# A change to a kernel

A Trainium2 kernel in raw Bass. Each change is traced through the code before it is run; then its result is given, and at the end why.

## The inputs

From the reference program:

~~~python
kernel_name = 'mk_recurrent_d1_jaxref_r4_507147'
_drawn_inputs = setup_inputs
def setup_inputs(seed: int=0):
    np.random.seed(seed)
    _w = jnp.asarray
    def _L0_attn_setup():
        import jax, jax.numpy as jnp
        import numpy as np
        import math
        NUM_RFS = 256
        DIM = 256
        OUT_DIM = 256
        B, S = (4, 512)
        def _rfs(xw, ab, AB, gs):
            dot_products = jnp.einsum('...d,rd->...r', xw, ab[:, None] * gs)
            correction = (0.5 * jnp.sum(xw * xw, axis=-1))[..., None] * (ab * ab)
            return 1.0 / math.sqrt(NUM_RFS) * AB * jnp.exp(dot_products - correction)
        key = jax.random.key(seed)
        k1, k2, k3, k4 = jax.random.split(key, 4)
        x = jax.random.normal(k1, (B, S, DIM), dtype=jnp.float32) * 0.03
        input_weights = jax.random.normal(k2, (OUT_DIM, DIM), dtype=jnp.float32) * 0.03
        xis = jax.random.uniform(k3, (NUM_RFS,), dtype=jnp.float32) * 0.5
        proj_matrix = jax.random.normal(k4, (NUM_RFS, DIM), dtype=jnp.float32)
        return {'x': x, 'input_weights': input_weights, 'xis': xis, 'proj_matrix': proj_matrix}
    _L0_attn_in = _L0_attn_setup()
    def _L0_ffn_setup():
        import jax, jax.numpy as jnp
        import numpy as np
        D_IN, D_HID = (256, 1024)
        def _ternary(key, shape):
            return jax.random.randint(key, shape, -1, 2).astype(jnp.float32)
        def _tlin(x, w, s):
            return jnp.einsum('bsi,oi->bso', x, w) * s
        key = jax.random.key(seed)
        ks = jax.random.split(key, 12)
        inv = lambda fan: 1.0 / np.sqrt(fan).astype(np.float32)
        return {'x': jax.random.normal(ks[0], (4, 512, D_IN), dtype=jnp.float32), 'w1_w': _ternary(ks[1], (D_HID, D_IN)), 'w1_s': jax.random.uniform(ks[2], (D_HID,), dtype=jnp.float32) * inv(D_IN), 'w2_w': _ternary(ks[3], (D_HID, D_IN)), 'w2_s': jax.random.uniform(ks[4], (D_HID,), dtype=jnp.float32) * inv(D_IN), 'h1_w': _ternary(ks[5], (D_HID, D_HID)), 'h1_s': jax.random.uniform(ks[6], (D_HID,), dtype=jnp.float32) * inv(D_HID), 'h2_w': _ternary(ks[7], (D_HID, D_HID)), 'h2_s': jax.random.uniform(ks[8], (D_HID,), dtype=jnp.float32) * inv(D_HID), 'w3_w': _ternary(ks[9], (D_IN, D_HID)), 'w3_s': jax.random.uniform(ks[10], (D_IN,), dtype=jnp.float32) * inv(D_HID)}
    _L0_ffn_in = _L0_ffn_setup()
    _d = {'L0_attn_x': _L0_attn_in['x'], 'L0_attn_input_weights': _L0_attn_in['input_weights'], 'L0_attn_xis': _L0_attn_in['xis'], 'L0_attn_proj_matrix': _L0_attn_in['proj_matrix'], 'L0_ffn_w1_w': _L0_ffn_in['w1_w'], 'L0_ffn_w1_s': _L0_ffn_in['w1_s'], 'L0_ffn_w2_w': _L0_ffn_in['w2_w'], 'L0_ffn_w2_s': _L0_ffn_in['w2_s'], 'L0_ffn_h1_w': _L0_ffn_in['h1_w'], 'L0_ffn_h1_s': _L0_ffn_in['h1_s'], 'L0_ffn_h2_w': _L0_ffn_in['h2_w'], 'L0_ffn_h2_s': _L0_ffn_in['h2_s'], 'L0_ffn_w3_w': _L0_ffn_in['w3_w'], 'L0_ffn_w3_s': _L0_ffn_in['w3_s']}
    _x0 = _d['L0_attn_x']
    _d['L0_attn_x'] = jax.random.normal(jax.random.fold_in(jax.random.key(seed), 1), (8, 1024, 256), dtype=_x0.dtype)
    del _x0
    return _d
def setup_inputs(seed=0):
    import zlib
    import numpy as np
    out = dict(_drawn_inputs(seed))
    spreads = {}
    factors = {}
    for name, (base, spread) in spreads.items():
        noise = np.random.default_rng([zlib.crc32(name.encode()), seed]).standard_normal(out[name].shape)
        drawn = base * np.exp(spread * noise) if base else spread * noise
        out[name] = jnp.asarray(drawn.astype(out[name].dtype))
    for name, factor in factors.items():
        out[name] = (out[name] * factor).astype(out[name].dtype)
    return out
~~~

## The kernel

This version passes the check below. Parts that the changes do not touch are left out, as marked.

~~~python
from contextlib import ExitStack
import concourse.bass as bass
from concourse import mybir
P = 128
D = 256
H = 1024
R = 256
T = 512
NB = T // P
KD = D // P
KH = H // P
Q = KH // 2
# ... lines 13 to 23 left out
NW = len(FAST)
# ... lines 25 to 29 left out
LOOKS_A_TILE = 7
WARM = 14
POWER_X = 2.0 ** 18
# ... lines 33 to 48 left out
TURNS = [("step", 0), ("round", 0), ("round", 1), ("round", 2), ("step", 1), ("round", 3), ("round", 4), ("mix", 0), ("round", 5),
# ... lines 50 to 58 left out
    def wait_ge(self, sem, value):
        if self.seen.get(id(sem), 0) < value:
            self.seen[id(sem)] = value
            self.engine.wait_ge(sem, value)
# ... lines 63 to 74 left out
def build(nc, x, win, proj, cols_in, w3s_in, wT, out):
    NH = x.shape[0] // T
    NT = NH // 2
    END = NT - 1
    with ExitStack() as ctx:
# ... lines 80 to 95 left out
        st = sb("st", [P, 2 * NB, 6])
        mv = sb("mv", [P, 2 * NB, 2])
# ... lines 98 to 102 left out
        with ExitStack() as first:
            def sf(name, shape, dt=F32):
                return first.enter_context(nc.sbuf_tensor(name, shape, dt))
            with ExitStack() as before_f:
                early = before_f.enter_context(nc.sbuf_tensor("early", [P, 2 * Q, T], F32))
            F_hi = sf("F_hi", [P, Q, T], F32R)
            F_lo = sf("F_lo", [P, Q, T], F16)
# ... lines 110 to 115 left out
            ring = [sf(f"ring{i}", [P, T], F32R) for i in range(RING)]
            quad = [sf(f"quad{i}", [P, Q, T]) for i in range(7)]
            split_hi = [sf(f"split_hi{i}", [P, Q, T], F32R) for i in range(2)]
            split_lo = [sf(f"split_lo{i}", [P, Q, T], F16) for i in range(2)]
            xT_hi = [sf(f"xT_hi{j}", [P, KD, T], F32R) for j in range(2)]
            xT_lo = [sf(f"xT_lo{j}", [P, KD, T], F16) for j in range(2)]
            xin = [sf(f"xin{j}", [P, NB, D]) for j in range(2)]
# ... lines 123 to 125 left out
            rows = sf("rows", [P, 4, T])
# ... lines 127 to 130 left out
        gxT = sb("gxT", [P, KD, T])
        gact = [sb(f"gact{i}", [P, KH, T]) for i in range(2)]
        gstage = sb("gstage", [P, T])
        gxin, gres, gs, gy = (sb(n, [P, NB, D]) for n in ("gxin", "gres", "gs", "gy"))
        ps = ctx.enter_context(nc.psum_tensor("ps", [P, 8, T], F32))
        hs = [nc.dram_tensor(f"hs{layer}", [Q, P, len(PIECES), T], F32).ap() for layer in range(2)]
# ... lines 137 to 141 left out
        xTf = [v[:, :, :].rearrange("p b d -> p (b d)").rearrange("p (k t) -> p k t", k=KD) for v in xin]
# ... lines 143 to 185 left out
        d_x0 = [sem(f"d_x0{i}") for i in range(2)]
# ... lines 187 to 198 left out
        rows_turned, own_turned, own_dots = sem("rows_turned"), sem("own_turned"), sem("own_dots")
# ... lines 200 to 202 left out
        root, cols_scaled, rows_hi, own_act = (sem(n) for n in ("root", "cols_scaled", "rows_hi", "own_act"))
# ... lines 204 to 208 left out
        stat, xn, norm, rows_lo, turned_f, g3_moved = (sem(n) for n in ("stat", "xn", "norm", "rows_lo", "turned_f", "g3_moved"))
# ... lines 210 to 215 left out
        wsum_made = sem("wsum_made")
        const, folded, pool_y, pool_out, pool_end = (sem(n) for n in ("const", "folded", "pool_y", "pool_out", "pool_end"))
        g_w, g_x, g_res, g_s, g_out = (sem(n) for n in ("g_w", "g_x", "g_res", "g_s", "g_out"))
        g_turned, g_gate, g_layer, g_down = (sem(n) for n in ("g_turned", "g_gate", "g_layer", "g_down"))
        g_xT, g_silu, g_gelu, g_silu_y = (sem(n) for n in ("g_xT", "g_silu", "g_gelu", "g_silu_y"))
        g_stat, g_gated, g_scaled, g_y, g_sum = (sem(n) for n in ("g_stat", "g_gated", "g_scaled", "g_y", "g_sum"))
        G_STATS = 2 * NB + 3 + 9 + NB
        SCALED, COPIED, SQUARES = 0, 2, 4
        NORMS, SQUARED_XIS, ROW, SUM, AMPS = 0, 2, 3, 4, 6
        def n_prod(t, L, w, m):
            return ((2 * t + L) * NW + w) * Q + m + 1
        def n_used(t, L, w, k):
            return ((2 * t + L) * NW + w) * (Q - 1) + k + 1
        def n_split(t, L, w, g):
            return ((2 * t + L) * NW + w) * 2 + g + 1
        def n_last(t, i, g):
            return (4 * t + i) * 2 + g + 1
        def n_block(t, L, m):
            return (2 * t + L) * Q + m + 1
        def n_sum(t, L, i, g):
            return (2 * t + L) * 8 + 2 * i + g + 1
        def n_gate(h, m):
            t, j = h // 2, h % 2
            if t == 0:
                return KH * j + m + 1
            return 2 * KH * t + GATED[m, j] + 1
        def n_gate_both(h, m):
            return max(n_gate(h, m), n_gate(h, m + 1))
        def n_step(t, n):
            return n + 1 if t == 0 else 2 * KH + 2 * EIGHT * (t - 1) + n + 1
        def n_seven(t, p):
            return SEVEN * (t - 1) + p + 1
        def n_third(t, p):
            return (SEVEN + 1 - p % 2) // 2 * (t - 1) + p // 2 + 1
        def n_turn(t, p, n):
            return len(TURN) * (t - 1) + TURN[p, n] + 1
# ... lines 252 to 260 stand in the diff
            return h + 1 if h < 2 else 2 + h // 2
        def n_y(h):
            return h ^ 1 if h < NH - 2 else NH - 2
        def n_x(h):
            return 16 * ((h + 1) // 2)
        pieces = [(t, L, w, k) for t in range(NT) for L in range(2) for w in range(NW) for k in range(Q)]
        def comes_raw(n):
            t, L, w, _ = pieces[n]
            return t == 0 and FAST[w][0][0] == "A" and (L, w) != (1, NW - 1)
        ring_count = [0] * RING
        fed = []
        for n in range(len(pieces)):
            if comes_raw(n):
                fed.append((d_first[n], 16) if n < RAW else (d_first[n // 2 % 12], 48))
            else:
                ring_count[n % RING] += 16
                fed.append((d_ring[n % RING], ring_count[n % RING]))
        def used(n):
            t, L, w, k = pieces[n]
            return (piece_used, n_used(t, L, w, k)) if k < Q - 1 else (prod, n_prod(t, L, w, Q - 1))
        stored = [16 * FOLD[:i + 1].count(FOLD[i]) for i in range(2 * Q)]
        def w12_part(m):
            return [begin <= m < end for begin, end in W12].index(True)
        def y_place(h, b):
            if h == NH - 2:
                return (0, 1, 4, 5)[b], 0
            return 2 * (h % 2) + b // 2, (b % 2) * D
        ORDER = [("b11", 0, 0), ("b22", 1, 1), ("b12", 1, 0), ("b21", 0, 1)]
        ORDER_END = [("b22", 1, 1), ("b12", 1, 0), ("b11", 0, 0), ("b21", 0, 1)]
        LAST = {"b11": 0, "b22": 1, "b12": 2, "b21": 3}
        def order_of(t):
            return ORDER if t < END else ORDER_END
        def last_slot(t, name):
            use = {"b11": 2, "b22": t % 2, "b12": (t + 1) % 2}
            return use[name] if name != "b21" else use[order_of(t)[0][0]]
        def place_of(t, name):
            return [v for v, _, _ in order_of(t)].index(name)
# ... lines 298 to 331 left out
        def _(e):
            on = Once(e)
            def load_x(h):
# ... lines 335 to 339 left out
                e.dma_start(xin[j][:, :, :], x_h[h]).then_inc(d_x[j], 16)
# ... lines 341 to 380 left out
            for part in range(2):
                e.dma_start(xin[0][:, 2 * part:2 * part + 2, :], x_h[0][:, 2 * part:2 * part + 2, :]).then_inc(d_x0[part], 16)
            e.dma_start(cols[:, :], cols_in).then_inc(d_cols, 16)
            on.wait_ge(d_x0[1], 16)
# ... lines 385 to 387 left out
            for t in range(NT):
# ... lines 389 to 395 left out
                else:
# ... lines 397 to 399 left out
                    else:
                        on.wait_ge(seven_mm, 7 * t)
                        e.dma_start(xin[0][:, :, :], x_h[h0]).then_inc(d_x[0], 16)
# ... lines 403 to 444 left out
            for b in range(NB):
# ... lines 446 to 449 left out
                e.dma_start(o_h[NH - 2][:, b, :], xin[0][:, b, :]).then_inc(d_out, 16)
# ... lines 451 to 456 left out
        def _(e):
# ... lines 458 to 490 left out
            def rows_out(h):
# ... lines 492 to 495 left out
                for c in range(4):
                    e.dma_start(z_h[j][:, :, :, c, :].rearrange("a i n j -> i n a j"),
                                xin[j][32 * c:32 * c + 32, :, :].rearrange("i b (k a j) -> i (b k) a j", k=KD, a=4)).then_inc(d_zout[j], 16)
            def rows_in(h):
# ... lines 500 to 504 left out
                e.dma_start(xT_hi[j][:, :, :].bitcast(F32),
# ... lines 506 to 604 left out
            for b in range(2):
                on.wait_ge(end_y, b + 1)
                on.wait_ge(d_x[0], 16 * NT)
                e.tensor_tensor(xin[0][:, b, :], xin[0][:, b, :], y_of(NH - 2)[:, b, :], ALU.add).then_inc(pool_end, 1)
# ... lines 609 to 612 left out
        def general_tensor(e, on):
            on.wait_ge(g_w, 16 * (2 * KD + 3 * KH))
            for h in range(NH):
                for kd in range(KD):
                    on.wait_ge(g_stat, G_STATS * (h + 1))
                    if h:
                        on.wait_ge(g_xT, KD * (h - 1) + kd + 1)
                    for b in range(NB):
                        tr = e.transpose(ps[:, kd, b * P:(b + 1) * P], gxin[:, b, kd * P:(kd + 1) * P], ident[:, :])
# ... lines 622 to 653 left out
        def _(e):
            on = Once(e)
            def turn_rows(h, banks):
                j = h % 2
                for b in range(NB):
                    on.wait_ge(xn, NB * h + b + 1)
                    for kd in range(KD):
                        tr = e.transpose(ps[:, banks[kd], b * P:(b + 1) * P], xin[j][:, b, kd * P:(kd + 1) * P], ident[:, :])
                        if b == NB - 1:
                            tr.then_inc(rows_turned, 1)
            def turn_first_rows():
                for b in range(NB):
                    on.wait_ge(xn, b + 1)
                    for kd in range(KD):
                        tr = e.transpose(ps[:, 2 * (b // 2) + kd, b % 2 * P:(b % 2 + 1) * P], xin[0][:, b, kd * P:(kd + 1) * P], ident[:, :])
                    if b % 2:
                        tr.then_inc(rows_turned, 1)
            def turn_own(dst, src, blk):
                for b in range(KD):
                    tr = e.transpose(dst[:, b * P:(b + 1) * P], src[:, b, blk * P:(blk + 1) * P], ident[:, :])
                tr.then_inc(own_turned, 1)
            def gate_product(bank, w, h, m, g, first, last):
                for k in range(KD):
                    weights = w[:, k, m * P:(m + 1) * P]
                    weights, moving = (weights, xT_hi[h % 2][:, k, :]) if g == 0 else (short(weights), xT_lo[h % 2][:, k, :])
                    mm = e.matmul(ps[:, bank, :], weights, moving, start=first and k == 0,
                                  stop=last and k == KD - 1, skip_group_check=False)
                return mm
            def gate_banks_free(t, n, i):
                was = before(t, n)
                if was is not None:
                    on.wait_ge((silu, gated)[i], (n_step(t, was), n_gate(*step_of(t, was)))[i])
                elif t:
                    on.wait_ge((g_c12, g_silu0)[n], n_seven(t, i))
            def gate_step(t, n, g):
                h, m = step_of(t, n)
                pair = (PAIRS if t else PAIRS0)[n]
                on.wait_ge(rows_hi, n_rows_hi(h))
                if t == 0:
                    for i in range(2):
                        on.wait_ge(d_w12[i][w12_part(m)], 16)
                gate_banks_free(t, n, 0)
                if g:
                    on.wait_ge(rows_lo, n_rows_lo(h))
                gate_product(pair[0], w1, h, m, g, True, False)
                gate_banks_free(t, n, 1)
                gate_product(pair[1], w2, h, m, g, True, False)
                on.wait_ge(rows_lo, n_rows_lo(h))
                gate_product(pair[0], w1, h, m, 1 - g, False, True).then_inc(gate_mm, 1)
# ... lines 703 to 709 stand in the diff
                            on.wait_ge(d_w12[i][w12_part(m)], 16)
                            for k in range(KD):
                                e.matmul(ps[:, PAIRS0[m][i], here], w[:, k, m * P:(m + 1) * P], xT_hi[0][:, k, here], start=k == 0, stop=False,
                                         skip_group_check=True)
                on.wait_ge(rows_lo, n_rows_lo(0))
                for m in range(2):
                    for i, w in enumerate((w1, w2)):
                        for k in range(KD):
                            mm = e.matmul(ps[:, PAIRS0[m][i], :], short(w[:, k, m * P:(m + 1) * P]), xT_lo[0][:, k, :], start=False,
                                          stop=k == KD - 1, skip_group_check=True)
                        mm.then_inc(gate_mm, 1)
            def first_free(t, bank):
                if bank == 7:
                    on.wait_ge(c_sum["b12"], n_block(t - 1, 1, Q - 1))
                elif bank >= 4:
                    on.wait_ge(seven_sum, 7 * (t - 1) + {5: 1, 4: 5, 6: 6}[bank])
                else:
                    on.wait_ge(scaled_y, 2 * n_y(2 * t - 1 - (bank < 2)) + 1 + bank % 2)
            def gate_seven(t, turn, lows):
                on.wait_ge(wsum_made, 4)
                for h in (2 * t, 2 * t + 1):
                    on.wait_ge(rows_hi, n_rows_hi(h))
                    on.wait_ge(rows_lo, n_rows_lo(h))
                T_hi, T_lo = slots_hi[(t - 1) % 2], slots_lo[(t - 1) % 2]
                for p, n, g, begun in [(p, n, (lows, 1 - lows)[g], g) for g in range(2) for p, n in turn]:
                    cols_p = slice(p * P, (p + 1) * P)
                    done = n_seven(t, p)
                    bank = OTHER_BANK[p] if n in (1, 3, 6) else FIRST_BANK[p]
                    if begun:
                        pass
                    elif n < 2 and p < Q:
                        first_free(t, bank)
                    elif n < 2 and p == Q:
                        on.wait_ge(g_silu0, n_seven(t, n))
                    elif n < 2:
                        on.wait_ge((g_c12, g_silu0)[n], n_seven(t, p - 3))
# ... lines 746 to 758 left out
                    x_, T_ = (xT_lo, T_lo) if g else (xT_hi, T_hi)
# ... lines 760 to 764 left out
            def dots(h, banks):
                j = h % 2
                for r in range(KD):
                    on.wait_ge(turned_f, 2 * h + 2)
                    on.wait_ge((silu, gated)[r], 2 * KH - 2 + (0 if h == 0 else 2))
                    for kd in range(KD):
                        mm = e.matmul(ps[:, banks[r], :], PT[:, kd, r * P:(r + 1) * P], xTf[j][:, kd, :], start=kd == 0, stop=kd == KD - 1)
# ... lines 772 to 905 left out
            for t in range(NT):
                h0, h1 = 2 * t, 2 * t + 1
                for m in range(2, KH if t == 0 else 0):
                    if t == 0 and m == 2:
                        on.wait_ge(turned_f, 2)
                    if t == 0 and m == 3:
                        on.wait_ge(own_act, SCALED + KD)
                        for kd in range(KD):
                            turn_own(ps[:, 0, kd * R:(kd + 1) * R], pj, kd)
                        on.wait_ge(d_wi, 16)
                        for kd in range(KD):
                            turn_own(ps[:, 1, kd * D:(kd + 1) * D], wi, kd)
                    if t == 0 and m == 4:
                        on.wait_ge(own_act, COPIED + 2)
                        for r in range(KD):
                            for kd in range(KD):
                                mm = e.matmul(ps[:, 0, r * D:(r + 1) * D], PT[:, kd, r * P:(r + 1) * P], wt[:, kd, :], start=kd == 0, stop=kd == KD - 1)
# ... lines 923 to 932 left out
                for i, (kind, n) in enumerate(TURNS if t else [("step", KH + n) for n in range(KH)]):
                    if kind == "step":
# ... lines 935 to 952 left out
        def general_scalar(e, on):
            for h in range(NH):
                for kd in range(KD):
                    on.wait_ge(g_turned, KD * h + kd + 1)
                    e.activation(gxT[:, kd, :], ps[:, kd, :], ACT.Identity).then_inc(g_xT, 1)
                for m in range(KH):
# ... lines 959 to 961 left out
                    e.activation(gstage[:, :], ps[:, 2 + 2 * (m % 2), :], ACT.Silu, scale=whole_col(0, m)).then_inc(g_silu, 1)
                for L in range(2):
                    for m in range(KH):
                        on.wait_ge(g_layer, KH * (2 * h + L) + m + 1)
                        e.activation(gact[1 - L][:, m, :], ps[:, 2 + m % 4, :], ACT.Gelu, scale=whole_col(2 + L, m)).then_inc(g_gelu, 1)
# ... lines 967 to 969 left out
        def _(e):
            on = Once(e)
            def rows_high(h):
                on.wait_ge(turned_f, 2 * h + 2)
                e.activation(xT_hi[h % 2][:, :, :], xTf[h % 2][:, :, :], ACT.Identity, scale=POWER_X).then_inc(rows_hi, 1)
            def gate_silu(t, n):
# ... lines 976 to 979 left out
                e.activation(stage[n % 2][:, :], ps[:, (PAIRS if t else PAIRS0)[n][0], :], ACT.Silu, scale=scale_col(0, m)).then_inc(silu, 1)
            def gate_seven(t, turn):
                for p, n in turn:
# ... lines 983 to 986 left out
                    if n == 0:
                        on.wait_ge(t_lo, 2 * t)
                        e.activation(c11, A, ACT.Identity).then_inc(g1_kept, 1)
                    elif n == 2:
                        if p >= Q:
                            on.wait_ge(gated, n_gate(2 * t, p - Q))
                        e.activation(c12, A, ACT.Identity).then_inc(g2_kept, 1)
                    elif n == 4 and p % 2 == 0:
# ... lines 995 to 998 left out
                        e.activation(c22, A, ACT.Identity).then_inc(g3_kept, 1)
            def gate_silus(t, part, ps_):
                for p in ps_:
                    _, _, c21, c22 = seven_places(t, p)
                    if part == 0:
# ... lines 1004 to 1008 left out
                        e.activation(c21, ps[:, FIRST_BANK[p], :], ACT.Silu, scale=scale_col(0, p)).then_inc(g_silu0, 1)
                    else:
                        on.wait_ge(g_c22, n_seven(t, p))
                        e.activation(c22, c22, ACT.Silu, scale=scale_col(0, p)).then_inc(g_silu1, 1)
            def rows_sums_high(t):
# ... lines 1014 to 1016 left out
                e.activation(here[:, 0:2, :], rows[:, 2:4, :], ACT.Identity, scale=POWER_X).then_inc(t_hi, 1)
                e.activation(here[:, 2:4, :], late_sums(t), ACT.Identity, scale=POWER_X).then_inc(t_hi, 1)
            def high(t, L, w, g):
# ... lines 1020 to 1034 left out
                e.activation(both(slots_hi[i], g), both(quad[at[t][L][name]], g), ACT.Identity, scale=POWER[L]).then_inc(hi, 1)
            def high_last(t, name, g):
# ... lines 1037 to 1047 left out
                e.activation(both(slots_hi[i], g), both(quad[at[t][2][name]], g), ACT.Identity, scale=POWER[2]).then_inc(last_hi, 1)
            def mixed_out(t, h, banks):
                j = h % 2
                for i in range(2):
# ... lines 1052 to 1057 left out
                    e.activation(pair_rows(s[j], i), ps[:, banks[i], :], ACT.Identity).then_inc(mixed, 1)
# ... lines 1059 to 1065 left out
            def block_out(t, L, name, m, kept):
# ... lines 1067 to 1070 left out
                e.activation(q[:, m, :], q[:, m, :], ACT.Gelu, scale=col).then_inc(gelu[name], 1)
            def product_out(t, L, w, m):
# ... lines 1073 to 1076 left out
                if w == 0:
                    e.activation(quad[v][:, m, :], here, ACT.Identity).then_inc(p1_kept, 1)
                elif w == 2:
                    e.activation(quad[b11][:, m, :], here, ACT.Identity).then_inc(u2_kept, 1)
                elif w == 4:
                    e.activation(quad[t1][:, m, :], here, ACT.Identity).then_inc(u3_kept, 1)
                elif w == 6:
                    e.activation(quad[b21][:, m, :], here, ACT.Gelu, scale=scale_col(2 + L, Q + m)).then_inc(gelu["b21"], 1)
                before_w, before_m = (w, m - 1) if m else (w - 1, Q - 1)
                if before_w == 1:
                    block_out(t, L, "b11", before_m, v)
                elif before_w == 4:
                    block_out(t, L, "b22", before_m, t1)
                elif before_w == 5:
                    block_out(t, L, "b12", before_m, b11)
            def look(i):
                n, part = i // 4, i % 4
                v = seen[n % 2][:, :]
                on.wait_ge(d_seen[n % 2], 16 * (n // 2 + 1))
                on.wait_ge(look_step, i)
                if part == 0:
                    e.activation(v, v, ACT.Abs).then_inc(look_step, 1)
                elif part == 1:
                    e.activation(signs[:, :], v, ACT.Sign, accum_out=tally[:, 2 * n:2 * n + 1]).then_inc(look_step, 1)
                elif part == 2:
                    e.activation(v, v, ACT.Sign, bias=1.0, scale=-1.0).then_inc(look_step, 1)
                else:
                    e.activation(signs[:, :], v, ACT.Abs, accum_out=tally[:, 2 * n + 1:2 * n + 2]).then_inc(look_step, 1)
            def seven_out(t, i):
                A = ps[:, 4, :]
                place = at[t + 1][0]["v"]
                on.wait_ge(seven_mm, 7 * t + i + 1)
                if i == 0:
                    on.wait_ge(last_lo, n_last(t, LAST["b22"], 1))
                    e.activation(quad[place][:, 0, :], A, ACT.Identity).then_inc(seven_kept, 1)
                elif i == 2:
                    e.activation(quad[place][:, KD, :], A, ACT.Identity).then_inc(seven_kept, 1)
# ... lines 1114 to 1120 stand in the diff
            for begin, end, power in ((0, 16, POWER_X), (16, 24, POWER[0]), (24, 32, POWER[1])):
# ... lines 1122 to 1127 stand in the diff
                for m in range(KH if t == 0 else 0):
                    if t == 0 and m == 1:
                        on.wait_ge(d_pj, 16)
                        for a in range(KD):
                            e.activation(pj[:, a, :], pj[:, a, :], ACT.Copy, scale=xis[:, a:a + 1]).then_inc(own_act, 1)
                    if t == 0 and m == 3:
                        on.wait_ge(own_turned, 2)
                        e.activation(PT[:, :, :], ps[:, 0, :].rearrange("p (a b) -> p a b", a=2), ACT.Identity).then_inc(own_act, 1)
                        on.wait_ge(own_turned, 4)
                        e.activation(wt, ps[:, 1, :].rearrange("p (a b) -> p a b", a=2), ACT.Identity).then_inc(own_act, 1)
                        on.wait_ge(d_wi, 16)
                        for a in range(KD):
                            e.activation(WF[:, 0, :], wi[:, a, :], ACT.Square, accum_out=ssw[:, a:a + 1]).then_inc(own_act, 1)
                            on.wait_ge(own_act, SQUARES + a + 1)
                    if t == 0 and m == 6:
                        for kd in range(KD):
                            on.wait_ge(rows_turned, 3 + kd)
                            e.activation(xT_hi[1][:, kd, :], ps[:, kd, :], ACT.Identity, scale=POWER_X).then_inc(rows_hi, 1)
                    gate_silu(t, m)
                if t:
                    for i, turn in enumerate(ROUNDS):
                        gate_seven(t, turn)
                        if i == 0:
                            features(t, 1)
                    for part in range(2):
                        gate_silus(t, part, (0, 1))
                    gate_silus(t, 0, (2, 3))
                    gate_silu(t, 0)
                    gate_seven(t, MORE[0])
                    gate_silus(t, 1, (2, 3))
                    gate_seven(t, MORE[2])
                    gate_silu(t, 1)
                    silu_out(h0 - 2)
                    gate_seven(t, MORE[4])
                    high(t, 0, 0, 0)
                    high(t, 0, 0, 1)
                    gate_silus(t, 1, (4,))
# ... lines 1165 to 1170 left out
                if t == 0:
                    e.activation(amp[:, 0, :], xis, ACT.Exp).then_inc(own_amp, 1)
                    for r in range(KD):
# ... lines 1174 to 1177 left out
                        e.activation(WS[:, r, :], WF[:, r, :], ACT.Copy, scale=amp[:, 2, r:r + 1]).then_inc(own_made, 1)
# ... lines 1179 to 1188 left out
                for L in range(2):
                    for w in range(NW):
                        for m in range(Q):
# ... lines 1192 to 1205 left out
                            if t and m % 2:
                                step = 4 * LOOKS_A_TILE * (t - 1) + 2 * (L * NW + w) + m // 2
                                if step < 4 * LOOKS:
                                    look(step)
# ... lines 1210 to 1234 left out
        def general_vector(e, on):
            var, y, u = (sm[:, i, 0:NB] for i in range(3))
            count = [0]
            def step(made):
                made.then_inc(g_stat, 1)
                count[0] += 1
            for h in range(NH):
                on.wait_ge(g_x, 16 * (h + 1))
                for b in range(NB):
                    step(e.bn_stats(st[:, b, :], gxin[:, b, :]))
                    on.wait_ge(g_stat, count[0])
                    step(e.bn_aggr(mv[:, b, :], st[:, b, :]))
                on.wait_ge(g_stat, count[0])
                step(e.tensor_scalar(var, mv[:, 0:NB, 1], 1e-5, None, ALU.add))
                on.wait_ge(g_stat, count[0])
                step(e.tensor_scalar(y.bitcast(I32), var.bitcast(I32), 1, None, ALU.logical_shift_right))
                on.wait_ge(g_stat, count[0])
                step(e.tensor_scalar(y.bitcast(I32), y.bitcast(I32), -1.0, RSQRT_SEED, ALU.mult, ALU.add))
                for _ in range(3):
                    on.wait_ge(g_stat, count[0])
                    step(e.scalar_tensor_tensor(out=u, in0=y, scalar=-0.5, in1=y, op0=ALU.mult, op1=ALU.mult))
                    on.wait_ge(g_stat, count[0])
                    step(e.tensor_tensor(u, u, var, ALU.mult))
                    on.wait_ge(g_stat, count[0])
                    step(e.scalar_tensor_tensor(out=y, in0=u, scalar=1.5, in1=y, op0=ALU.add, op1=ALU.mult))
                on.wait_ge(g_stat, count[0])
                for b in range(NB):
                    step(e.tensor_scalar(gxin[:, b, :], gxin[:, b, :], mv[:, b, 0:1], sm[:, 1, b:b + 1], ALU.subtract, ALU.mult))
# ... lines 1263 to 1278 left out
        def _(e):
            on = Once(e)
            stats = [0]
            def step(made):
                made.then_inc(stat, 1)
                stats[0] += 1
                return stats[0]
            def first_means(part):
                on.wait_ge(d_x0[part], 16)
                e.bn_stats(st[:, 2 * part, :], xin[0][:, 2 * part, :])
                return step(e.bn_stats(st[:, 2 * part + 1, :], xin[0][:, 2 * part + 1, :]))
            def first_aggregate(part, after):
                on.wait_ge(stat, after)
                e.bn_aggr(mv[:, 2 * part, :], st[:, 2 * part, :])
                return step(e.bn_aggr(mv[:, 2 * part + 1, :], st[:, 2 * part + 1, :]))
            def first_inverse(part):
                on.wait_ge(root, part + 1)
                return step(e.reciprocal(sm[:, 1, 2 * part:2 * part + 2], sm[:, 0, 2 * part:2 * part + 2]))
            def first_square(part, after):
                y, u = (sm[:, i, 2 * part:2 * part + 2] for i in (1, 2))
                on.wait_ge(stat, after)
                return step(e.scalar_tensor_tensor(out=u, in0=y, scalar=-0.5, in1=y, op0=ALU.mult, op1=ALU.mult))
            def first_times(part, after):
                u = sm[:, 2, 2 * part:2 * part + 2]
                on.wait_ge(stat, after)
                return step(e.scalar_tensor_tensor(out=u, in0=mv[:, 2 * part:2 * part + 2, 1], scalar=1e-5, in1=u, op0=ALU.add, op1=ALU.mult))
            def first_better(part, after):
                y, u = (sm[:, i, 2 * part:2 * part + 2] for i in (1, 2))
                on.wait_ge(stat, after)
                return step(e.scalar_tensor_tensor(out=y, in0=u, scalar=1.5, in1=y, op0=ALU.add, op1=ALU.mult))
            def normalise(h, b, after):
                j = h % 2
                i = NB * j + b
                on.wait_ge(stat, after)
                e.tensor_scalar(xin[j][:, b, :], xin[j][:, b, :], mv[:, i, 0:1], sm[:, 1, i:i + 1], ALU.subtract, ALU.mult).then_inc(xn, 1)
            def means(h, b):
# ... lines 1315 to 1317 left out
                e.bn_stats(st[:, i, :], xin[j][:, b, :])
                step(e.bn_stats(st[:, i + 1, :], xin[j][:, b + 1, :]))
            def aggregate(n0, n1):
                on.wait_ge(stat, stats[0])
                for i in range(n0, n1):
                    step(e.bn_aggr(mv[:, i, :], st[:, i, :]))
            def seed(n0, n1):
                var, y = (sm[:, i, n0:n1] for i in (0, 1))
                on.wait_ge(stat, stats[0])
                step(e.tensor_scalar(var, mv[:, n0:n1, 1], 1e-5, None, ALU.add))
                on.wait_ge(stat, stats[0])
                step(e.tensor_scalar(y.bitcast(I32), var.bitcast(I32), 1, None, ALU.logical_shift_right))
                on.wait_ge(stat, stats[0])
                step(e.tensor_scalar(y.bitcast(I32), y.bitcast(I32), -1.0, RSQRT_SEED, ALU.mult, ALU.add))
            def newton(n0, n1):
                var, y, u = (sm[:, i, n0:n1] for i in range(3))
                on.wait_ge(stat, stats[0])
                step(e.scalar_tensor_tensor(out=u, in0=y, scalar=-0.5, in1=y, op0=ALU.mult, op1=ALU.mult))
                on.wait_ge(stat, stats[0])
                step(e.tensor_tensor(u, u, var, ALU.mult))
                on.wait_ge(stat, stats[0])
                step(e.scalar_tensor_tensor(out=y, in0=u, scalar=1.5, in1=y, op0=ALU.add, op1=ALU.mult))
            def norms(h, n0, n1):
                y, q = (sm[:, i, n0:n1] for i in (1, 3))
                on.wait_ge(stat, stats[0])
# ... lines 1343 to 1345 left out
                step(e.tensor_tensor(q, mv[:, n0:n1, 1], y, ALU.mult))
                on.wait_ge(stat, stats[0])
                e.scalar_tensor_tensor(out=q, in0=q, scalar=-0.5 * D, in1=y, op0=ALU.mult, op1=ALU.mult).then_inc(norm, 1)
            def next_rows(h0, i):
# ... lines 1350 to 1357 left out
                elif i < 13:
                    for b in range(2):
                        normalise(h0 + (i - 9) // 2, 2 * ((i - 9) % 2) + b, stats[0])
                else:
                    norms(h0 + 1, 0, 2 * NB)
            def second_rows(i):
# ... lines 1364 to 1371 left out
                elif i < 9:
                    for b in range(2):
                        normalise(1, 2 * (i - 7) + b, stats[0])
                else:
                    norms(1, NB, 2 * NB)
            def turn_blocks(h):
                j = h % 2
                on.wait_ge(d_zin[j], 16 * (h // 2))
                for kd in range(KD):
                    src = xT_hi[j][:, :, :].bitcast(F32).rearrange("p c (b k n) -> p c b k n", b=2, k=KD)[:, :, :, kd, :]
                    e.transpose(xTf[j][:, kd, :].rearrange("p (c b n) -> p c b n", c=2, b=2), src).then_inc(turned_f, 1)
            def split_rows(h):
                j = h % 2
                on.wait_ge(rows_hi, n_rows_hi(h))
                e.scalar_tensor_tensor(out=xT_lo[j][:, :, :], in0=xTf[j][:, :, :], scalar=POWER_X, in1=xT_hi[j][:, :, :].bitcast(F32),
                                       op0=ALU.mult, op1=ALU.subtract).then_inc(rows_lo, 1)
# ... lines 1388 to 1427 left out
            def rows_sums_low(t):
                high, here = slots_hi[t % 2], slots_lo[t % 2]
                for g, v in enumerate((rows[:, 2:4, :], late_sums(t))):
                    on.wait_ge(t_hi, 2 * t + g + 1)
                    e.scalar_tensor_tensor(out=here[:, 2 * g:2 * g + 2, :], in0=v, scalar=POWER_X, in1=high[:, 2 * g:2 * g + 2, :].bitcast(F32),
# ... lines 1433 to 1502 left out
                e.tensor_tensor(t2, b22, t1, ALU.subtract).then_inc(row_sum, 1)
                on.wait_ge(lo, n_split(t, 1, 4, 1))
                e.tensor_tensor(t34[:, 0, :], b22, b12, ALU.subtract).then_inc(row_sum, 1)
                on.wait_ge(row_sum, 4 * t + 2)
                e.tensor_tensor(t34[:, 1, :], b21, t2, ALU.subtract).then_inc(row_sum, 1)
            def seven(t, i):
                B, A, E = (ps[:, bank, :] for bank in (5, 4, 6))
                f = quad[at[t + 1][0]["v"]]
                q = {(r, j): f[:, KD * j + r, :] for r in range(KD) for j in range(2)}
                def exponent(r, j, src):
                    on.wait_ge(d_qin[j], 16 * (t + 2))
                    e.scalar_tensor_tensor(out=q[r, j].rearrange("p (b q) -> p b q", b=NB), in0=qrow[j][:, :].rearrange("p (q b) -> p b q", b=NB),
                                           scalar=ab2[:, r:r + 1], in1=src.rearrange("p (b q) -> p b q", b=NB),
                                           op0=ALU.mult, op1=ALU.add).then_inc(seven_sum, 1)
                on.wait_ge(seven_mm, 7 * t + i + 1)
                if i == 1:
                    on.wait_ge(seven_kept, 3 * t + 1)
                    e.tensor_tensor(q[0, 0], B, q[0, 0], ALU.add).then_inc(seven_sum, 1)
                    on.wait_ge(seven_sum, 7 * t + 1)
                    exponent(0, 0, q[0, 0])
                elif i == 4:
                    on.wait_ge(seven_kept, 3 * t + 3)
                    e.tensor_tensor(q[1, 1], E, q[1, 1], ALU.add).then_inc(seven_sum, 1)
                    on.wait_ge(seven_sum, 7 * t + 3)
                    exponent(1, 1, q[1, 1])
                elif i == 5:
                    exponent(1, 0, A)
                elif i == 6:
                    e.tensor_tensor(q[0, 1], E, q[0, 1], ALU.add).then_inc(seven_sum, 1)
                    on.wait_ge(seven_sum, 7 * t + 6)
                    exponent(0, 1, q[0, 1])
            def scale_y(h):
                t, j = h // 2, h % 2
                n = 3 if j == 0 else 2 if t < END else 1
                on.wait_ge(own_vec, AMPS + 3)
                for i in range(2):
                    on.wait_ge(down_mm, n_down(t, n, 2 * i + 1))
# ... lines 1540 to 1565 stand in the diff
                e.tensor_copy(xTf[0][:, kd, :].rearrange("p (a b) -> p a b", a=2), ps[:, kd:kd + 3:2, 0:T // 2]).then_inc(turned_f, 1)
            for t in range(NT):
                h0, h1 = 2 * t, 2 * t + 1
                for m in range(KH if t == 0 else 0):
                    if t == 0:
                        for i in range(3 * m - 1, 3 * m + 2):
                            if 0 <= i < 10:
                                second_rows(i)
                        if m == 2:
                            on.wait_ge(own_act, SQUARES + KD)
                            for b in range(KD):
                                e.tensor_scalar(QBw[:, b, :], ssw[:, b:b + 1].to_broadcast([P, P]), -0.5, None, ALU.mult).then_inc(own_vec, 1)
                            on.wait_ge(d_cols, 16)
                            e.tensor_tensor(ab2[:, :], xis, xis, ALU.mult).then_inc(own_vec, 1)
                        elif m == 4:
                            on.wait_ge(own_turned, 5)
                            e.tensor_copy(qw, ps[:, 1, 0:D]).then_inc(own_vec, 1)
                            on.wait_ge(own_vec, ROW + 1)
                            on.wait_ge(own_vec, SQUARED_XIS + 1)
                            on.wait_ge(own_dots, KD)
                            for r in range(KD):
                                e.scalar_tensor_tensor(out=WF[:, r, :], in0=qw, scalar=ab2[:, r:r + 1], in1=ps[:, 0, r * D:(r + 1) * D],
# ... lines 1588 to 1594 stand in the diff
                            for kd in range(KD):
                                e.tensor_copy(xTf[1][:, kd, :], ps[:, kd, :]).then_inc(turned_f, 1)
                    gate(t, m)
                if t:
                    scale_y(h0 - 2)
                    for turn in ROUNDS:
                        gate_seven(t, turn)
                    gate_block(t, 0)
                    gate_block(t, 1)
                    gate(t, 0)
                    gate_seven(t, MORE[1])
                    gate_block(t, 2)
                    gate_block(t, 3)
                    gate(t, 1)
                    gate_seven(t, MORE[4])
                    low(t, 0, 0, 0)
                    low(t, 0, 0, 1)
                    gate_seven(t, MORE[6])
                    for p in range(Q, SEVEN):
                        gate_block(t, p, (0,))
                    low(t, 0, 1, 0)
                    low(t, 0, 1, 1)
                    for p in range(Q, SEVEN):
                        gate_block(t, p, (1,))
                for n in range(0 if t else KH):
                    if n < Q:
                        low(t, 0, n // 2, n % 2)
                    gate(t, KH + n)
                if t == 0:
                    on.wait_ge(own_amp, 1)
                    e.tensor_scalar(amp[:, 1, :], amp[:, 0, :], 1.0 / 16.0, None, ALU.mult).then_inc(own_vec, 1)
                    on.wait_ge(own_vec, AMPS + 1)
                    e.tensor_tensor(amp[:, 2, :], amp[:, 1, :], amp[:, 1, :], ALU.mult).then_inc(own_vec, 1)
                    on.wait_ge(d_w3s, 16)
                    e.tensor_scalar(w3c[:, 0, :], w3c[:, 0, :], 1.0 / POWER[2], None, ALU.mult).then_inc(own_vec, 1)
                    for n in range(2 * KD):
                        j, r = n // KD, n % KD
# ... lines 1632 to 1708 left out
                for n in range(4):
# ... lines 1710 to 1723 left out
                    if t == END and n == 1:
                        on.wait_ge(silu_y, n_y(h1) + 1)
                        on.wait_ge(mixed, 2 * h1 + 2)
                        gated_all = step(e.tensor_tensor(y_of(h1), y_of(h1), s[1][:, :, :], ALU.mult))
                        on.wait_ge(stat, gated_all)
# ... lines 1729 to 1738 left out
            def end_added(b):
                on.wait_ge(end_y, b + 1)
                on.wait_ge(d_x[0], 16 * NT)
                e.tensor_tensor(xin[0][:, b, :], xin[0][:, b, :], y_of(NH - 2)[:, b, :], ALU.add).then_inc(end_out, 1)
# ... lines 1743 to 1756 left out
def kernel(**inputs):
# ... lines 1758 to 1762 left out
    def by_partition(v):
        return v.reshape(-1, P).T
# ... lines 1765 to 1772 left out
    for n in ("w1", "w2", "h1", "h2", "w3"):
        arrays["in_" + n] = a[f"ffn_{n}_w"].T
# ... lines 1775 to 1783 left out
~~~

## The check

Each version is built for the chip and then run in the instruction-level simulator with its race detector on. The run must end, and the outputs must be finite and agree with the reference within bounds. A version can fail by a data race, a semaphore race, a deadlock, NaN or inf, wrong values, a read of memory that it has not written, or a refusal by the build. The simulator fills memory that was never written with NaN and refuses most reads of bytes that still belong to an earlier tile.

## Change 1, to the kernel above

~~~diff
--- before.py
+++ after.py
@@ -252,9 +252,9 @@
         def n_down(t, n, b):
             return (4 * t + n) * NB + b + 1
         def n_rows_hi(h):
-            return 2 * h + 1 if h < 2 else h + 2
+            return 2 * h + 2 if h < 2 else h + 3
         def n_rows_lo(h):
-            return 2 * h + 3 if h < 2 else h + 4
+            return 2 * h + 2 if h < 2 else h + 3
         def n_feat(h):
             return 2 * h + 2 if h < 2 else h + 3
         def n_norm(h):
@@ -703,7 +703,7 @@
                 gate_product(pair[1], w2, h, m, 1 - g, False, True).then_inc(gate_mm, 1)
             def first_steps():
                 for part in range(2):
-                    on.wait_ge(*((rows_hi, 1), (rows_lo, 1))[part])
+                    on.wait_ge(rows_hi, part + 1)
                     here = slice(part * T // 2, (part + 1) * T // 2)
                     for m in range(2):
                         for i, w in enumerate((w1, w2)):
@@ -1114,7 +1114,7 @@
                 elif i == 4:
                     e.activation(quad[place][:, KD + 1, :], A, ACT.Identity).then_inc(seven_kept, 1)
             for part in range(2):
-                on.wait_ge(stat, (2, 4)[part])
+                on.wait_ge(stat, (2, 6)[part])
                 on.wait_ge(const, 3)
                 e.activation(sm[:, 0, 2 * part:2 * part + 2], mv[:, 2 * part:2 * part + 2, 1], ACT.Sqrt, bias=eps[:, :]).then_inc(root, 1)
             on.wait_ge(d_cols, 16)
@@ -1122,6 +1122,8 @@
                 e.activation(cols_s[:, begin:end], cols[:, begin:end], ACT.Copy, scale=1.0 / power).then_inc(cols_scaled, 1)
             on.wait_ge(rows_turned, 1)
             e.activation(xT_hi[0][:, :, 0:T // 2], ps[:, 0:2, 0:T // 2], ACT.Identity, scale=POWER_X).then_inc(rows_hi, 1)
+            on.wait_ge(rows_turned, 2)
+            e.activation(xT_hi[0][:, :, T // 2:T], ps[:, 2:4, 0:T // 2], ACT.Identity, scale=POWER_X).then_inc(rows_hi, 1)
             on.wait_ge(cols_scaled, 3)
             for t in range(NT):
                 h0, h1 = 2 * t, 2 * t + 1
@@ -1540,26 +1542,27 @@
                     e.tensor_tensor(y_rows(h, i).rearrange("p (a b) -> p a b", a=2), ps[:, 2 * j + i, :].rearrange("p (a b) -> p a b", a=2),
                                     w3c[:, :, :].to_broadcast([P, 2, D]), ALU.mult).then_inc(scaled_y, 1)
             a0 = first_aggregate(0, first_means(0))
-            a1 = first_means(1)
-            a1 = first_aggregate(1, a1)
+            on.wait_ge(d_x0[1], 16)
+            e.bn_stats(st[:, 2, :], xin[0][:, 2, :])
             a0 = first_inverse(0)
             a0 = first_square(0, a0)
+            a1 = step(e.bn_stats(st[:, 3, :], xin[0][:, 3, :]))
+            a0 = first_times(0, a0)
+            a1 = first_aggregate(1, a1)
+            a0 = first_better(0, a0)
+            normalise(0, 0, a0)
             a1 = first_inverse(1)
-            a0 = first_times(0, a0)
+            normalise(0, 1, a0)
             a1 = first_square(1, a1)
-            a0 = first_better(0, a0)
             a1 = first_times(1, a1)
-            normalise(0, 0, a0)
             a1 = first_better(1, a1)
-            normalise(0, 1, a0)
             normalise(0, 2, a1)
             normalise(0, 3, a1)
             norms(0, 0, NB)
-            on.wait_ge(rows_turned, 2)
-            e.tensor_scalar(xT_hi[0][:, :, T // 2:T], ps[:, 2:4, 0:T // 2], POWER_X, None, ALU.mult).then_inc(rows_lo, 1)
             for part in range(2):
                 here = slice(part * T // 2, (part + 1) * T // 2)
-                on.wait_ge(*((rows_hi, 1), (rows_lo, 1))[part])
+                on.wait_ge(rows_turned, part + 1)
+                on.wait_ge(rows_hi, part + 1)
                 e.scalar_tensor_tensor(out=xT_lo[0][:, :, here], in0=ps[:, 2 * part:2 * part + 2, 0:T // 2], scalar=POWER_X,
                                        in1=xT_hi[0][:, :, here].bitcast(F32), op0=ALU.mult, op1=ALU.subtract).then_inc(rows_lo, 1)
             for kd in range(KD):
@@ -1588,7 +1591,7 @@
                                                        op0=ALU.mult, op1=ALU.add).then_inc(own_vec, 1)
                         elif m == 6:
                             for kd in range(KD):
-                                on.wait_ge(rows_hi, 2 + kd)
+                                on.wait_ge(rows_hi, 3 + kd)
                                 e.scalar_tensor_tensor(out=xT_lo[1][:, kd, :], in0=ps[:, kd, :], scalar=POWER_X, in1=xT_hi[1][:, kd, :].bitcast(F32),
                                                        op0=ALU.mult, op1=ALU.subtract).then_inc(rows_lo, 1)
                         elif m == 7:
~~~

### Trace

1. The hunks, in diff order.
   - `n_rows_hi` / `n_rows_lo`: the thresholds on `rows_hi` and `rows_lo` change.
   - `first_steps` on TensorE: both halves now wait on `rows_hi`, 1 then 2.
   - ScalarE Sqrt loop: the part 1 wait on `stat` goes from 4 to 6. It reads `mv[:, 2:4, 1]` and writes `sm[:, 0, 2:4]`.
   - ScalarE: a new activation writes `xT_hi[0][:, :, T // 2:T]` from PSUM banks 2 and 3 after `rows_turned` 2, with `rows_hi` +1.
   - VectorE prologue: the statistics chains of parts 0 and 1 are re-interleaved over `st`, `mv`, `sm`, `stat`, `root` and `xn`. The VectorE `tensor_scalar` that wrote the second half of `xT_hi[0]` goes, along with its `rows_lo` increment. The `xT_lo[0]` loop gets new waits.
   - VectorE at `m == 6`: the `rows_hi` wait becomes `3 + kd`.

2. Threshold functions. Is every increment counted?
   - `rows_hi`: two ScalarE activations for half-tile 0 give 1 and 2. At `m == 6` the two `kd` activations give 3 and 4. Each later `rows_high(h)` adds one, so h=2 reaches 5. The new function gives n(0)=2, n(1)=4, n(2)=5, which agrees.
   - `rows_lo`: two `scalar_tensor_tensor` give 1 and 2, `m == 6` gives 3 and 4, and `split_rows(2)` gives 5. The new function gives 2, 4, 5, which agrees.
   - The VectorE wait `3 + kd` gives 3 and 4, matching the `kd` activation that writes the slice read as `in1`.

3. `first_steps`. Part 0 waits `rows_hi` 1, set by the activation writing columns 0 to 255. Part 1 waits 2, set by the new activation writing columns 256 to 511. Both increments come from one engine, and the Trainium skill states ScalarE's queue is strict FIFO. Each matmul reads only `here`, so the bytes are covered. The later `on.wait_ge(rows_lo, n_rows_lo(0))` needs 2, reached after both low halves.

4. The new activation. Is the operand legal? It is a ScalarE read of fp32 PSUM and a write of F32R in SBUF, the same form as the first-half line. Banks 2 and 3 are filled by `turn_first_rows` for b = 2, 3 (`2 * (b // 2) + kd`), and the increment on b = 3 makes `rows_turned` 2, which is awaited. The VectorE read of banks 2 and 3 for part 1 waits `rows_hi` 2, so it starts after this activation is complete. VectorE's part 0 read is of banks 0 and 1, so no bank is shared while both run. The later `tensor_copy` over banks 0 to 3 follows that wait on VectorE. `PAIRS0` is left out, so its banks cannot be compared here.

5. VectorE statistics: count `stat` by hand. `step` adds one increment and returns the running total.
   - `first_means(0)`: the first `bn_stats` has no increment, the second gives 1.
   - `first_aggregate(0, 1)`: the first `bn_aggr` has none, the second gives 2.
   - `e.bn_stats(st[:, 2, :], ...)`: bare, no increment.
   - `first_inverse(0)`: waits `root` 1, gives 3.
   - `first_square(0, 3)`: gives 4.
   - `a1 = step(e.bn_stats(st[:, 3, :], ...))`: gives 5.
   - `first_times(0, 4)`: gives 6.
   - `first_aggregate(1, 5)`: waits 5; `bn_aggr` into `mv[:, 2, :]` has none, `bn_aggr` into `mv[:, 3, :]` gives 7.
   - `first_better(0, 6)`: gives 8.
   - `first_inverse(1)` 9, `first_square(1)` 10, `first_times(1)` 11, `first_better(1)` 12.
   The total is 12, as before (4 + 8), so later waits built from `stats[0]` keep their base.

6. Does `on.wait_ge(stat, (2, 6)[part])` cover the Sqrt inputs?
   - Part 0 waits 2, set by the second `bn_aggr` of part 0; `mv[:, 0:2, 1]` is complete.
   - Part 1 reads `mv[:, 2:4, 1]`. Its producers are the two `bn_aggr` of `first_aggregate(1, a1)`, and the completion mark of the second is 7.
   - Value 6 is set by `first_times(0, a0)`, which writes `sm[:, 2, 0:2]` and stands one call before `first_aggregate(1, a1)`.
   In the passing code the order was means 0 (1), aggregate 0 (2), means 1 (3), aggregate 1 (4), so 4 was exact. The new position is 7, one more than the wait.

7. Could another wait order the Sqrt after the aggregates? Before the part 1 Sqrt, ScalarE executes only `stat` 2 for part 0, `stat` 6, `const` 3 (satisfied already for part 0, and dropped by `Once`), and its own part 0 activation. None comes from the part 1 `bn_aggr`. Could VectorE's queue supply the order? FIFO places `bn_aggr` after `first_times`, which is the wrong side: the increment to 6 happens before either `bn_aggr` has completed. In the other direction, nothing makes the `bn_aggr` wait for Sqrt; `first_aggregate(1, a1)` waits only `stat` 5. So the ScalarE read of `mv[:, 2:4, 1]` and the VectorE writes of `mv[:, 2, :]` and `mv[:, 3, :]` are unordered both ways.

8. What shows first? When `stat` reaches 6, ScalarE is released just as VectorE proceeds to the two `bn_aggr`. The accesses fall close together on the same SBUF bytes. Before this point `mv` slots 2 and 3 hold nothing written by printed code, so an early read would also be a read of memory that was never written, which holds NaN fill. That is a consequence of the same missing order; the unordered pair exists on every schedule.

9. Remaining places in the chain.
   - `st[:, 2, :]` is read by the part 1 aggregate after `stat` 5, the completion of the later `bn_stats`, with several awaited VectorE steps in between.
   - `normalise(0, 0, a0)` waits 8, set by `first_better(0)`; `normalise(0, 2, a1)` waits 12.
   - `first_inverse(1)` waits `root` 2, set by the part 1 Sqrt, which needs only 6. There is no cycle: 6 does not depend on `root` 2.
   - The separate `y` and `u` column slices of parts 0 and 1 do not overlap.

10. Weighing. The `rows_hi` and `rows_lo` renumbering is consistent, and the moved half-tile conversion is ordered. The `stat` wait of 6 is one short of the part 1 aggregate's 7, leaving the Sqrt read of `mv` against the VectorE writes without any order. The forecast is a data race on `mv[:, 2:4]`, with a read of NaN fill as the possible alternative symptom.

Verdict before the run: it fails with a data race (chance of passing: 3 in 100).

### Result

The version failed with a data race.

~~~text
RaceCondition: Single-core race (core 0)
READ(mv) without proper synchronization with prior op WRITE(mv) which is DVE instruction #10, but this READ is only synchronized with DVE instructions through #9.
Prior Instruction I-16728 : DVE BNStatsAggregate wait:S[stat]>=5 out=[dt.float32@mv_set+4:[[16, 128], [1, 2]]] in=[dt.float32@st_set+12:[[48, 128], [1, 6]]] 
Current Instruction I-12961 : ACT Activation wait:S[stat]>=6 out=[dt.float32@sm_set+2:[[32, 128], [1, 2]]] in=[dt.float32@mv_set+5:[[16, 128], [2, 2]], dt.float32@eps_set:[[1, 128], [1, 1]], 1, 0] func=ActivationFunctionType.Sqrt  update:S[root]++1
~~~

## Trying a fix

Steps 5 and 6 found this fault. The message's ACT Sqrt waits `stat` 6, the mark of `first_times(0, a0)`, while the write it names, DVE instruction #10, is the first `bn_aggr` of `first_aggregate(1, a1)`, whose pair is marked 7. The Sqrt must wait for 7.

~~~diff
--- before.py
+++ after.py
@@ -1115,5 +1115,5 @@
                     e.activation(quad[place][:, KD + 1, :], A, ACT.Identity).then_inc(seven_kept, 1)
             for part in range(2):
-                on.wait_ge(stat, (2, 6)[part])
+                on.wait_ge(stat, (2, 7)[part])
                 on.wait_ge(const, 3)
                 e.activation(sm[:, 0, 2 * part:2 * part + 2], mv[:, 2 * part:2 * part + 2, 1], ACT.Sqrt, bias=eps[:, :]).then_inc(root, 1)
~~~

The seventh increment of `stat` belongs to the second part 1 `bn_aggr`, so both `mv` slots are written before the Sqrt reads them. VectorE reaches that increment without needing `root` 2, so no cycle arises, and no total changes. The remaining risk is a second fault that the race hid, such as the bare first `bn_aggr` having no mark of its own, a form the passing version already used, or a bank in the left-out `PAIRS0`. Chance of passing: 88 in 100.

The patched version passed the check.

The run confirms that waiting for 7 orders the part 1 Sqrt after both part 1 aggregates in the simulator; the patched version was not run on a chip. The patch cures the fault: 7 is the first value that covers both writes, so it adds no surplus order. It gives up no part of the change. The pass also shows no fault hidden behind the race, though no run tested the other hunks alone.

## Why change 1 failed

The deciding rule is a wait on the producer's completion: the consumer on another engine must be ordered after it, here by a wait for at least the count that the increment on the last producer brings. That increment also covers the bare first `bn_aggr`, which stands before it on the same engine. The skill overview says that engines run in parallel and synchronise only through semaphores; the count comes from the code. Before the change, the literal 4 was exactly the mark of the second part 1 `bn_aggr`.

A chip would be exposed too: the Sqrt may take stale variances for blocks 2 and 3.

The trace in hindsight. The forecast was right, and by the true cause. Steps 5 to 7 decided it, and they hold.

Recounted, the prologue gives 12 increments, the same as the old 4 + 8, and the `rows_hi` thresholds 2, 4 and 5 match the activations.

Step 8's NaN-fill symptom did not show; the race was reported instead. Step 4 left the banks of `PAIRS0` open because those lines are left out. The patched version's pass showed no fault there, nor in the renumbered thresholds or the moved half-tile conversion, for the simulator only. The trace named no second fault.

To carry over. When instructions that share one counting semaphore are re-interleaved, recount the value that the last producer of each cross-engine consumer brings, and check that the consumer's wait is at least that value or that another chain of waits orders the pair.
